# A change to a kernel

A Trainium2 kernel in Tile. Each change is traced through the code before it is run; then its result is given, and at the end why.

## The inputs

From the reference program:

~~~python
kernel_name = 'mk_gps_d4_gnn_r32_3acf6d'
~~~

The reference program's inputs, by name, type and shape:

~~~text
x: float32 [3125, 256]
src: int32 [50000]
dst: int32 [50000]
edge_weight: float32 [50000]
node_vec: float32 [3125]
L0_gnn_weight: float32 [256, 256]
L0_gnn_bias: float32 [256]
L0_mix_Wq: float32 [256, 256]
L0_mix_bq: float32 [256]
L0_mix_Wk: float32 [256, 256]
L0_mix_bk: float32 [256]
L0_mix_Wv: float32 [256, 256]
L0_mix_bv: float32 [256]
L0_mix_Wo: float32 [256, 256]
L0_mix_bo: float32 [256]
L0_mix_W1: float32 [256, 1024]
L0_mix_b1: float32 [1024]
L0_mix_W2: float32 [1024, 256]
L0_mix_b2: float32 [256]
L0_mix_ln1_g: float32 [256]
L0_mix_ln1_b: float32 [256]
L0_mix_ln2_g: float32 [256]
L0_mix_ln2_b: float32 [256]
L0_ffn_Wr: float32 [256, 8]
L0_ffn_br: float32 [8]
L0_ffn_W1: float32 [8, 256, 256]
L0_ffn_b1: float32 [8, 256]
L0_ffn_g1: float32 [8, 256]
L0_ffn_be1: float32 [8, 256]
L0_ffn_m1: float32 [8, 256]
L0_ffn_v1: float32 [8, 256]
L0_ffn_W2: float32 [8, 256, 256]
L0_ffn_b2: float32 [8, 256]
L0_ffn_g2: float32 [8, 256]
L0_ffn_be2: float32 [8, 256]
L0_ffn_m2: float32 [8, 256]
L0_ffn_v2: float32 [8, 256]
L0_ffn_Wo: float32 [8, 256, 256]
L0_ffn_bo: float32 [8, 256]
L1_gnn_W1: float32 [512, 256]
L1_gnn_a_src1: float32 [1, 4, 128]
L1_gnn_a_dst1: float32 [1, 4, 128]
L1_gnn_b1: float32 [512]
L1_gnn_W2: float32 [256, 512]
L1_gnn_a_src2: float32 [1, 1, 256]
L1_gnn_a_dst2: float32 [1, 1, 256]
L1_gnn_b2: float32 [256]
L1_mix_kln_weight: float32 [8, 1, 32]
L1_mix_kln_bias: float32 [8, 1, 32]
L1_mix_vln_weight: float32 [8, 1, 32]
L1_mix_vln_bias: float32 [8, 1, 32]
L1_ffn_Wr: float32 [256, 8]
L1_ffn_W1s: float32 [256, 1024]
L1_ffn_b1s: float32 [1024]
L1_ffn_W2s: float32 [1024, 256]
L1_ffn_b2s: float32 [256]
L1_ffn_W1p: float32 [8, 256, 1024]
L1_ffn_b1p: float32 [8, 1024]
L1_ffn_W2p: float32 [8, 1024, 256]
L1_ffn_b2p: float32 [8, 256]
L2_gnn_W1: float32 [256, 256]
L2_gnn_a_src1: float32 [4, 64]
L2_gnn_a_dst1: float32 [4, 64]
L2_gnn_b1: float32 [256]
L2_gnn_W2: float32 [256, 256]
L2_gnn_a_src2: float32 [1, 256]
L2_gnn_a_dst2: float32 [1, 256]
L2_gnn_b2: float32 [256]
L2_mix_t: float32 [4]
L2_mix_w_qkv: float32 [256, 384]
L2_mix_mem_kv: float32 [2, 4, 32, 4]
L2_mix_w_out: float32 [128, 256]
L2_mix_b_out: float32 [256]
L2_mix_g_out: float32 [256]
L2_mix_g_pre: float32 [256]
L2_ffn_attention_mask: float32 [8, 1, 1, 128]
L2_ffn_wr: float32 [256, 1]
L2_ffn_br: float32 [1]
L2_ffn_w1: float32 [256, 1024]
L2_ffn_b1: float32 [1024]
L2_ffn_w2: float32 [1024, 256]
L2_ffn_b2: float32 [256]
L3_gnn_gat_w: float32 [256, 256]
L3_gnn_gat_a_src: float32 [4, 64]
L3_gnn_gat_a_tgt: float32 [4, 64]
L3_gnn_gat_b: float32 [256]
L3_gnn_ln_local_g: float32 [256]
L3_gnn_ln_local_b: float32 [256]
L3_gnn_ln_global_g: float32 [256]
L3_gnn_ln_global_b: float32 [256]
L3_gnn_ln2_g: float32 [256]
L3_gnn_ln2_b: float32 [256]
L3_gnn_in_proj_w: float32 [512, 256]
L3_gnn_conv_w: float32 [256, 4]
L3_gnn_conv_b: float32 [256]
L3_gnn_x_proj_w: float32 [48, 256]
L3_gnn_dt_proj_w: float32 [256, 16]
L3_gnn_dt_proj_b: float32 [256]
L3_gnn_A_log: float32 [256, 16]
L3_gnn_D_param: float32 [256]
L3_gnn_out_proj_w: float32 [256, 256]
L3_gnn_wl: float32 [256, 256]
L3_gnn_wg: float32 [256, 256]
L3_gnn_ff1_w: float32 [512, 256]
L3_gnn_ff1_b: float32 [512]
L3_gnn_ff2_w: float32 [256, 512]
L3_gnn_ff2_b: float32 [256]
L3_mix_Wq: float32 [256, 256]
L3_mix_Wk: float32 [256, 256]
L3_mix_Wv: float32 [256, 256]
L3_mix_Wm: float32 [256, 256]
L3_mix_W1: float32 [512, 512]
L3_mix_W2: float32 [512, 256]
L3_mix_g1: float32 [256]
L3_mix_b1: float32 [256]
L3_mix_g2: float32 [256]
L3_mix_b2: float32 [256]
L3_ffn_gate_w: float32 [256, 8]
L3_ffn_gate_b: float32 [8]
L3_ffn_w1: float32 [8, 256, 1024]
L3_ffn_b1: float32 [8, 1024]
L3_ffn_w2: float32 [8, 1024, 256]
L3_ffn_b2: float32 [8, 256]
~~~

## The kernel

This version passes the check below. Parts that the changes do not touch are left out, as marked.

~~~python
from contextlib import ExitStack
from itertools import chain
import numpy as np
import concourse.bacc as bacc
import concourse.bass as bass
import concourse.tile as tile
from concourse import mybir
from concourse.bass_utils import run_bass_kernel_spmd
from concourse.masks import make_identity
F32 = mybir.dt.float32
BF16 = mybir.dt.bfloat16
I32 = mybir.dt.int32
# ... lines 13 to 15 left out
PSUM = bass.MemoryType.PSUM
DRAM = bass.MemoryType.DRAM
N = 3125
D = 256
E = 50000
P = 125
NT = N // P
# ... lines 23 to 25 left out
GW = GB * P
# ... lines 27 to 29 left out
WIN = 8
# ... lines 31 to 36 left out
SC = NB // P + 2
# ... lines 38 to 48 left out
MAXB = (2 * N + 8 * (BLK - 1)) // BLK
OFTEN = 29
CAP = 489
GROUPS = [(g, min(4, NT - g)) for g in range(0, NT, 4)]
# ... lines 53 to 65 left out
LISTS, LISTED = list_sizes()
LB = -(-LISTED // 128)
class Net:
    def __init__(self, tc, ins):
        self.tc, self.nc, self.ins = tc, tc.nc, ins
        self.flip = 0
    def pool(self, name, bufs=1, space=None, side=None):
# ... lines 73 to 78 left out
    def evac(self, out, in_):
        self.flip ^= 1
        if self.flip:
            self.nc.vector.tensor_copy(out, in_)
        else:
            self.nc.scalar.copy(out, in_)
# ... lines 85 to 147 left out
    def turn(self, psum, out, x, nt, chunks=KC, evac=None):
# ... lines 149 to 173 left out
    def begin(self, es):
# ... lines 175 to 178 left out
        self.ident = c.tile([128, 128], F32, name="ident")
        make_identity(nc, self.ident)
        self.X = c.tile([P, NT, D], F32, name="X")
# ... lines 182 to 187 left out
        self.earlier = c.tile([P, P], F32, name="earlier")
        nc.vector.tensor_scalar(self.earlier, self.diff, 0.0, None, op0=ALU.is_lt)
# ... lines 190 to 219 left out
    def marks(self, out, values, first, op=ALU.is_equal):
        p, k, w, _ = out.shape
# ... lines 222 to 233 left out
        self.sums = ExitStack()
# ... lines 235 to 254 left out
        self.tiles, self.places_in = q, r
# ... lines 256 to 261 left out
        ps = self.few.tile([128, 512], F32, name="few")
# ... lines 263 to 265 left out
            before = self.found2.tile([P, step // 2, TURNS + 1, 2], BF16, name="before")
# ... lines 267 to 275 left out
    def prepare_adjacency(self):
# ... lines 277 to 280 left out
        ps = self.few.tile([128, 512], F32, name="few")
# ... lines 282 to 298 left out
        more = self.dram.tile([2 * P, 2], F32, name="more")
        for k, (j0, j1, n, c, p) in enumerate(MORE):
# ... lines 301 to 309 left out
        at = tp.tile([P, SC], I32, name="at")
# ... lines 311 to 332 left out
                bank = self.banks.tile([128, 4, 128], F32, name="bank")
# ... lines 334 to 337 left out
        one = tp.tile([P, 1], F32, name="one")
        nc.vector.memset(one, 1.0)
        ps = self.few.tile([128, 512], F32, name="few")
# ... lines 341 to 361 left out
        ps = self.few.tile([128, 512], F32, name="few")
# ... lines 363 to 373 left out
    def prepare_lists(self):
# ... lines 375 to 387 left out
        at = tp.tile([128, LB], I32, name="l_at")
        nc.vector.tensor_copy(at, start)
# ... lines 390 to 392 left out
        for b in range(LB):
            self.gather(got[:, b].rearrange("p e k -> p (e k)"), self.records, at[:, b:b + 1])
# ... lines 395 to 412 left out
        bank = self.banks.tile([128, 4, 128], F32, name="bank")
        for k, what in enumerate((dest, held)):
            for b in range(LB):
                nc.tensor.transpose(bank[:, k * LB + b, :], what[:, b, :], self.ident)
# ... lines 417 to 424 left out
        one = tp.tile([128, 1], F32, name="l_one")
        nc.vector.memset(one, 1.0)
        ps = self.few.tile([128, 512], F32, name="few")
# ... lines 428 to 441 left out
    def edge_marks(self, pool, d, code, steps, place):
        nc = self.nc
        q0, n = LISTS[d]
        most = max(n for _, n in LISTS.values())
# ... lines 446 to 449 left out
        row = pool.tile([128, most * SLOT], BF16, name="l_row", bufs=2)
# ... lines 451 to 455 left out
    def fill_adjacency(self):
        nc = self.nc
        stretches = [(0, NB, 0)] + [(c * P + p, (j1 - j0) * n, k + 1)
                                    for k, (j0, j1, n, c, p) in enumerate(MORE)]
        marked = {}
        def marks_of(index):
            f, n, k = next(t for t in stretches if t[0] <= index < t[0] + t[1])
# ... lines 463 to 475 left out
        thick = max(j1 for _, j1, n, _, _ in MORE if n > 1)
        most = []
        for b0 in range(0, NB, CHUNK * BANK):
            n = min(CHUNK * BANK, NB - b0)
            block = self.blocks.tile([P, NT, CHUNK * BANK * FEW], F32, name="block")
            for j0 in range(b0, b0 + n, BANK):
                m = min(BANK, b0 + n - j0)
                bank = self.banks.tile([128, 4, 128], F32, name="bank")
                todo = [(j, j) for j in range(j0, j0 + m)]
                for f, t, k, c, p in MORE:
                    todo += [(j, c * P + p + (j - f) * k + i) for j in range(max(j0, f), min(j0 + m, t))
                             for i in range(k)]
                for i, (j, index) in enumerate(todo):
                    place, code = marks_of(index)
                    nc.tensor.matmul(bank[:P, j - j0, :P], place, code, start=(i == 0),
                                     stop=(i == len(todo) - 1), skip_group_check=True)
                o = (j0 - b0) * FEW
# ... lines 493 to 495 left out
            for part in (slice(0, EVEN), slice(EVEN, P)):
                stores.append(nc.sync.dma_start(rows[part, :, b0 * FEW:(b0 + n) * FEW],
                                                block[part, :, :n * FEW]))
            if b0 < thick:
                most.append(self.kept.tile([P, 1], F32, name=f"most{len(most)}"))
                nc.vector.tensor_reduce(most[-1], block[:, :, :min(n, thick - b0) * FEW], axis=AX.XY, op=ALU.max)
                if b0 + n >= thick:
# ... lines 503 to 505 left out
                    nc.tensor.transpose(ps[:1, :P], most[-1], self.ident[:P, :P])
# ... lines 507 to 511 left out
        self.apart(stores, "other destinations, or other sources")
    def any_adjacency(self):
        nc, tc = self.nc, self.tc
        with ExitStack() as es:
# ... lines 516 to 521 left out
            nc.sync.dma_start(si, self.ins["src"].rearrange("(p c) -> p c", p=P))
            nc.sync.dma_start(di, self.ins["dst"].rearrange("(p c) -> p c", p=P))
# ... lines 524 to 540 left out
            wt = ap.tile([P, (2 * WIN - 1) * P], F32, name="wt")
            nc.vector.memset(wt[:, :(WIN - 1) * P], 1.0)
            nc.vector.memset(wt[:, WIN * P:], 1024.0)
            mid = wt[:, (WIN - 1) * P:WIN * P]
            nc.vector.tensor_scalar(mid, self.diff, 0.0, 1024.0, op0=ALU.is_gt, op1=ALU.mult)
            nc.vector.tensor_add(mid, mid, self.earlier)
            sums = ap.tile([P, EC], F32, name="sums")
# ... lines 548 to 551 left out
            windows = [[] for _ in range(EC // WIN)]
            for c0 in range(0, EC, step):
                for w0 in range(c0, c0 + step, WIN):
                    ps = pp.tile([128, WIN // 4, 512], F32, name="ps_key")
                    for j in range(WIN):
                        nc.tensor.transpose(ps[:P, j // 4, j % 4 * P:(j % 4 + 1) * P],
                                            key[:, w0 + j:w0 + j + 1].to_broadcast([P, P]),
                                            self.ident[:P, :P])
                    for j in range(WIN):
                        scr = wp.tile([P, WIN // 4, 4 * P], F32, name="scr")
                        nc.vector.scalar_tensor_tensor(
                            scr, ps[:P, :, :4 * P], key[:, w0 + j:w0 + j + 1],
                            wt[:, (WIN - 1 - j) * P:(2 * WIN - 1 - j) * P].rearrange("p (b f) -> p b f", f=4 * P),
                            op0=ALU.is_equal, op1=ALU.mult, accum_out=sums[:, w0 + j:w0 + j + 1])
                cs = slice(c0, c0 + step)
# ... lines 567 to 570 left out
                for c in range(c0, c0 + step):
# ... lines 572 to 576 left out
                    if w < EC // WIN - 1:
                        for other in windows[w]:
                            tc.declare_no_dep(st.ins, other.ins, reason="cells of one window differ")
                    for other in windows[w - 1] if w else ():
                        tc.add_manual_dep(st.ins, other.ins.name, mybir.DependencyInfo(
# ... lines 582 to 584 left out
    def layer_input(self, pool=None, xn=None, xnt=None, pp=None):
# ... lines 586 to 588 left out
        with self.pool("li", 2) as wp, ExitStack() as es:
            pp = pp or es.enter_context(self.pool("li_ps", 4, PSUM))
            for g, n in GROUPS:
                self.normed(wp, xn[:, g:g + n, :], self.X[:, g:g + n, :], n, 1e-5, "li")
                self.turn(pp, xnt[:, :, g * P:(g + n) * P], xn[:, g:g + n, :], n)
# ... lines 594 to 604 left out
    def hidden_steps(self, psum, out, w1, xt, chunks, func, bias=None, scale=None):
        nt = xt[0].shape[-1]
        for f in range(chunks):
            ps = psum.tile([128, 512], F32, name="ps_hidden", tag="mm")
# ... lines 609 to 616 left out
    def outward_steps(self, psum, ht, w2, chunks, n, use, bias=None):
        for j0 in range(0, n, 2):
            ps = psum.tile([128, 512], F32, name="ps_out", tag="mm")
            for j in range(j0, min(j0 + 2, n)):
                y = ps[:P, (j - j0) * D:(j - j0 + 1) * D]
# ... lines 622 to 624 left out
            for j in range(j0, min(j0 + 2, n)):
                use(j, ps[:P, (j - j0) * D:(j - j0 + 1) * D])
            yield
    def attention_keys(self, wp, prefix, xnt, biased, banks):
        nc = self.nc
        kvs = wp.tile([128, KC, 132], F32, name="kvs")
        with ExitStack() as es:
# ... lines 632 to 636 left out
            for k, name in enumerate(("Wk", "Wv")):
                nc.sync.dma_start(wkv[:, :, k * D:(k + 1) * D],
                                  self.ins[prefix + name].rearrange("(c p) m -> p c m", p=128))
            more = []
            if biased:
# ... lines 642 to 646 left out
                more = [(ones, bkv)]
            acc = ap.tile([128, KC, 256], F32, name="kv")
            for i in range(NT):
                ps = pp.tile([128, 512], F32, name="ps_kv", tag="mm")
                self.product(ps[:P, :], [xnt[:, c, i * P:(i + 1) * P] for c in range(KC)] + [a for a, _ in more],
                             [wkv[:, c, :] for c in range(KC)] + [b for _, b in more])
# ... lines 653 to 668 left out
    def attention_queries(self, qp, pp, xs, wq, kvs, n):
# ... lines 670 to 682 left out
        self.turn(pp, att[:, :, :w], o[:, :n, :], n, evac=nc.scalar.copy)
# ... lines 684 to 700 left out
    def probabilities(self, pool, psum, xnt, wr, br=None, p=None, g=0, n=NT):
        nc = self.nc
        if p is None:
            p = pool.tile([P, NT, 8], F32, name="prob")
        ps = psum.tile([128, 512], F32, name="ps_router", tag="mm")
# ... lines 706 to 712 left out
        else:
            nc.vector.tensor_add(part, logits, br[:, None, :].to_broadcast([P, n, 8]))
        m = pool.tile([P, n], F32, name="prob_m")
        nc.vector.tensor_reduce(m, part, axis=AX.X, op=ALU.max)
        nc.vector.tensor_sub(part, part, m[:, :, None].to_broadcast([P, n, 8]))
        nc.scalar.activation(part, part, AF.Exp)
        nc.vector.tensor_reduce(m, part, axis=AX.X, op=ALU.add)
# ... lines 720 to 737 stand in the diff
        with ExitStack() as es:
            wp = es.enter_context(self.pool("m0_w"))
            kp = es.enter_context(self.pool("m0", 2))
            wo = self.weight(wp, "L0_mix_Wo")
            w1 = self.weight(wp, "L0_mix_W1")
            w2 = self.weight(wp, "L0_mix_W2")
            b1 = self.cols(wp, "L0_mix_b1")
            g1, c1, g2, c2 = (self.rows(wp, "L0_mix_" + k) for k in ("ln1_g", "ln1_b", "ln2_g", "ln2_b"))
            g1t, c1t = (wp.tile([128, KC], F32, name=k) for k in ("ln1_gt", "ln1_bt"))
            for t, k in ((g1t, "ln1_g"), (c1t, "ln1_b")):
                nc.sync.dma_start(t, self.ins["L0_mix_" + k].rearrange("(c p) -> p c", p=128))
            bo, b2 = (self.parts(wp, "L0_mix_" + k) for k in ("bo", "b2"))
# ... lines 750 to 756 left out
            def front(g, n, into):
# ... lines 758 to 771 left out
                self.turn(pp, att[:, :, :w], o[:, :n, :], n, evac=nc.scalar.copy)
# ... lines 773 to 780 left out
                yield from self.outward_steps(pp, att, wo, KC, n, first, (ones, bo))
# ... lines 782 to 793 left out
            yield from front(*GROUPS[0], got)
            for k, (g, n) in enumerate(GROUPS):
                w = n * P
                y = got.pop()
                more = front(*GROUPS[k + 1], got) if k + 1 < len(GROUPS) else iter(())
# ... lines 799 to 803 left out
                for work in (tail, more, tail, more):
                    next(work, None)
# ... lines 806 to 811 left out
                for f, _ in enumerate(self.hidden_steps(pp, h[:, :, :w], w1, [x1t[:, c, :w] for c in range(KC)], 8,
                                                        AF.Relu, b1)):
                    if f in (2, 4, 6, 7):
                        next(more, None)
                    yield
                self.through(more)
# ... lines 818 to 821 left out
        pre = pool.tile([P, NT], F32, name="pre")
        self.nc.vector.tensor_scalar(pre, self.outdeg, 1.0, None, op0=ALU.max)
        self.rsqrt(pool, pre, pre, "pre")
        return w, pre
    def l0_gnn_project(self, pool, xnt, w, pre, pp):
        nc = self.nc
        h = [pool.tile([P, NT, D + 1], BF16, name=f"h0{k}") for k in range(3)]
        with self.pool("g0p_k", 3) as kp:
            for k in range(3):
                nc.gpsimd.memset(h[k][:, :, D:D + 1], float(k == 0))
            for g, n in GROUPS:
# ... lines 833 to 843 left out
    def l0_rest(self, h, rest):
        nc = self.nc
        with ExitStack() as es:
# ... lines 847 to 849 left out
            for g in range(NG):
                acc = [pp.tile([128, 512], F32, name=f"rest{b}") for b in range(GB)]
                for s in range(NT):
# ... lines 853 to 856 left out
                    more = ap.tile([P, GW], BF16, name="rmore")
                    nc.vector.tensor_sub(more, a, few)
                    for b in range(GB):
                        for k in range(3):
                            nc.tensor.matmul(acc[b][:P, :D + 1], more[:, b * P:(b + 1) * P], h[k][:, s, :],
# ... lines 862 to 867 left out
    def l0_gnn(self, project, rest, xnt, tp):
        nc = self.nc
        with ExitStack() as es:
# ... lines 871 to 876 left out
            for g in range(NG):
# ... lines 878 to 903 left out
                for b0, n in ((0, 3), (3, 2)):
# ... lines 905 to 907 left out
                    self.turn(tp, xnt[:, :, i * P:(i + n) * P], x[:, :n, :], n)
# ... lines 909 to 914 left out
    def l0_ffn(self, lp, xnt, arrive):
        nc = self.nc
        pre = "L0_ffn_"
        with ExitStack() as es:
            sp = es.enter_context(self.pool("f0"))
            wp = es.enter_context(self.pool("f0_w", 2))
            kp = es.enter_context(self.pool("f0_k", 2))
            pp = es.enter_context(self.pool("f0_ps", 4, PSUM))
            wr = self.weight(sp, pre + "Wr")
            br = self.rows(sp, pre + "br")
            prob = sp.tile([P, NT, 8], F32, name="prob")
            turns = [[GROUPS[0]], [GROUPS[-1], GROUPS[1]]] + [[group] for group in GROUPS[2:-1]]
            def route(turn):
# ... lines 928 to 934 stand in the diff
                s = sp.tile(list(v.shape), F32, name="bn_s" + k)
                nc.vector.tensor_scalar(v, v, 1e-3, None, op0=ALU.add)
                self.rsqrt(sp, s, v, "bn" + k)
                nc.vector.tensor_mul(s, s, g)
                nc.vector.tensor_sub(b, b, m)
                nc.vector.tensor_mul(b, b, s)
                nc.vector.tensor_add(b, b, be)
# ... lines 942 to 945 left out
            tiles = iter(LISTS)
            beside = iter(())
            for turn in turns:
                for e in range(8):
                    w1 = self.weight(wp, pre + "W1", view=self.ins[pre + "W1"][e])
                    w2 = self.weight(wp, pre + "W2", view=self.ins[pre + "W2"][e])
                    wo = self.weight(wp, pre + "Wo", view=self.ins[pre + "Wo"][e])
                    ce = slice(e * KC, (e + 1) * KC)
                    for g, n in turn:
# ... lines 955 to 957 left out
                        self.hidden(pp, h1[:, :, :w], w1, [xnt[:, c, g * P:g * P + w] for c in range(KC)],
                                    KC, AF.Relu, bias[0][:, ce], scale[0][:, ce])
                        self.hidden(pp, h2[:, :, :w], w2, [h1[:, c, :w] for c in range(KC)],
                                    KC, AF.Relu, bias[1][:, ce], scale[1][:, ce])
                        def use(j, ps):
                            x = self.X[:, g + j, :]
                            nc.vector.scalar_tensor_tensor(x, ps, prob[:, g + j, e:e + 1], x,
# ... lines 965 to 972 stand in the diff
                        if d is not None:
                            self.edge_marks(mk, d, *needs)
                    if e == 5 and turn is not turns[-1]:
                        route(turns[turns.index(turn) + 1])
                self.through(beside)
                beside = chain.from_iterable(arrive(pp, g, n) for g, n in turn)
            self.through(beside)
    def layer0(self):
        over = ExitStack()
        with self.under_way:
# ... lines 983 to 985 left out
            for k, _ in enumerate(self.l0_mix(self.xnt0)):
                if k in (6, 18):
                    next(lists, None)
                for _ in range(2 if k >= NT and k % 3 else 1):
                    next(fill, None)
# ... lines 991 to 1014 left out
        ends = GROUPS[0][0], GROUPS[-2][0] + GROUPS[-2][1] - 1
# ... lines 1016 to 1037 left out
    def project_steps(self, pool, xnt, prefix, wname, heads, names, tag, listed=False, weights=None):
        nc = self.nc
        m = self.ins[prefix + wname].shape[-1]
# ... lines 1041 to 1067 left out
    def edge_max(self, mp, rp, pp, top, al, heads, loops):
        nc = self.nc
        for g in range(NG):
# ... lines 1071 to 1085 left out
            for h in range(heads):
                for b0 in range(0, GB, 3):
                    n = min(3, GB - b0)
                    ps = pp.tile([128, 512], F32, name="ps_run")
                    for b in range(n):
                        nc.tensor.transpose(ps[:P, b * P:(b + 1) * P],
                                            run[:, h, (b0 + b) * P:(b0 + b + 1) * P],
                                            self.ident[:P, :P])
# ... lines 1094 to 1108 left out
    def gat_sum(self, h, al, c, heads, width, loops, use, spare=2):
        nc = self.nc
        per = min(512 // (width + 1), heads)
        banks = -(-GB * heads // per)
        with ExitStack() as es:
# ... lines 1114 to 1124 left out
            for g in range(NG):
# ... lines 1126 to 1138 left out
                def logits(s):
                    a = ap.tile([P, GW], F32, name="a")
                    self.load_edges(a, self.adj_rows(), s, g)
                    if loops and s // GB == g:
                        blk = a[:, (s % GB) * P:(s % GB + 1) * P]
                        nc.gpsimd.tensor_add(blk, blk, self.ident[:P, :P])
# ... lines 1145 to 1167 left out
    def gat_spans(self, pool, al, heads, listed=False):
# ... lines 1169 to 1176 left out
        with self.pool("sp_ps", 2, PSUM) as pp:
            for k0 in range(0, 2 * heads, 4):
                n = min(4, 2 * heads - k0)
                ps = pp.tile([128, 512], F32, name="ps_ext", tag="mm")
                for j in range(n):
                    nc.tensor.transpose(ps[:P, j * P:(j + 1) * P],
                                        ext[:, k0 + j:k0 + j + 1].to_broadcast([P, P]), self.ident[:P, :P])
# ... lines 1184 to 1194 left out
    def gat(self, h, al, heads, width, loops, use, eps=0.0):
# ... lines 1196 to 1212 left out
    def gat_factors(self, sp, far, al, heads, out=None):
# ... lines 1214 to 1216 left out
        pre = sp.tile([P, NT, heads], F32, name="gpre")
# ... lines 1218 to 1220 left out
        nc.scalar.activation(pre, over, AF.Exp, scale=0.2)
        nc.scalar.activation(over if out is None else out, over, AF.Exp, scale=0.8)
# ... lines 1223 to 1228 left out
    def gat_lists(self, far, full, h, al, heads, width, loops, use, plan):
        nc = self.nc
        groups, first, batch, flight, piece = plan
        one = width + 1
# ... lines 1233 to 1235 left out
        per = min(512 // one, heads)
        begin = sum(n for _, n in groups)
        lists = {d: LISTS[d] for d in range(begin, NT)}
        most = max(n for _, n in lists.values())
        with ExitStack() as es:
            sp = es.enter_context(self.pool("gl"))
            over = full[:, :, cells:]
            mine, _, pre = self.gat_factors(sp, far, al, heads, over)
# ... lines 1244 to 1253 left out
            banks = max(-(-n * heads // per) for _, n in groups)
            table = self.dram.tile([N, cells + heads], F32, name=f"list_rows{heads}_{width}_{loops}")
            waiting, active, jobs = [], [], []
            def advance():
                for job in active[::-1]:
                    if next(job, self) is self:
                        active.remove(job)
                if waiting:
                    job = waiting.pop(0)
                    if next(job, self) is not self:
                        active.append(job)
                if jobs:
                    job = jobs.pop(0)
                    if next(job, self) is not self:
                        jobs.insert(1, job)
            def given(more):
                for job in more:
                    next(job)
                jobs.extend(more)
            def edges(s, i0, n):
                a = ap.tile([P, n * P], F32, name="a")
                self.halves(nc.sync, a, self.adj_rows()[s * P:(s + 1) * P, i0 * P:(i0 + n) * P])
                if loops and i0 <= s < i0 + n:
                    blk = a[:, (s - i0) * P:(s - i0 + 1) * P]
                    nc.vector.tensor_add(blk, blk, self.ident[:P, :P])
# ... lines 1279 to 1311 left out
            def by_tile(sums, j, i, den=None):
                ps = pp.tile([128, 512], F32, name="ps_sum", tag="mm")
                for k in range(sums.shape[1]):
                    nc.tensor.transpose(ps[:P, k * 128:(k + 1) * 128], sums[:, k, j * P:(j + 1) * P], self.ident)
# ... lines 1316 to 1368 left out
                x = op.tile([P, heads, one], F32, name="sums")
# ... lines 1370 to 1444 left out
            for k, (d, j0) in enumerate(batches):
# ... lines 1446 to 1470 left out
                at = marks[:, j0 % piece:j0 % piece + m, :]
# ... lines 1472 to 1487 left out
                        x = op.tile([128, pairs, P], F32, name="sums", bufs=3)
# ... lines 1489 to 1504 left out
    def gat_products(self, far, h, al, heads, width, loops, use):
        nc = self.nc
        per = min(512 // (width + 1), heads)
        banks = -(-GB * heads // per)
        with ExitStack() as es:
# ... lines 1510 to 1534 left out
            for g in range(NG):
# ... lines 1536 to 1542 left out
                for s in range(NT):
                    a = ap.tile([P, GW], F32, name="a")
                    self.load_edges(a, self.adj_rows(), s, g)
                    if loops and s // GB == g:
                        blk = a[:, (s % GB) * P:(s % GB + 1) * P]
                        nc.vector.tensor_add(blk, blk, self.ident[:P, :P])
# ... lines 1549 to 1567 left out
                for job in jobs:
                    next(job)
            while jobs:
                advance()
    def sums_by_feature(self, es, mine, over, h, weigh, heads, width, loops, use):
        nc = self.nc
        pairs = heads // 2
        most = max(n for _, n in COLUMNS) * P
# ... lines 1576 to 1580 left out
        pp = es.enter_context(self.pool("gf_ps", 2, PSUM))
        def tile_work(sums, j, i):
            js = slice(j * P, (j + 1) * P)
            ps = pp.tile([128, 512], F32, name="ps_sum", tag="mm")
            for k in range(pairs + 1):
                nc.tensor.transpose(ps[:P, k * 128:(k + 1) * 128], sums[:, k, js], self.ident)
# ... lines 1587 to 1591 left out
        def advance():
            for job in active[::-1]:
                if next(job, self) is self:
                    active.remove(job)
            if waiting:
                job = waiting.pop(0)
                if next(job, self) is not self:
                    active.append(job)
        for i0, n in COLUMNS:
# ... lines 1601 to 1610 left out
            for s in range(NT):
                a = ap.tile([P, most], F32, name="a")
                self.halves(nc.sync, a[:, :w], self.adj_rows()[s * P:(s + 1) * P, i0 * P:i0 * P + w])
                if loops and i0 <= s < i0 + n:
                    blk = a[:, (s - i0) * P:(s - i0 + 1) * P]
                    nc.vector.tensor_add(blk, blk, self.ident[:P, :P])
# ... lines 1617 to 1640 left out
            sums = op.tile([128, pairs + 1, most], F32, name="sums")
# ... lines 1642 to 1683 left out
    def outcome(steps):
        while True:
            try:
                next(steps)
# ... lines 1688 to 1690 left out
    def through(steps):
        for _ in steps or ():
            pass
    def elu(self, pool, x, tag, bufs=None):
# ... lines 1695 to 1701 left out
    def last_weights(self, pool, prefix, wide):
        chunks = wide // 128
        w2 = pool.tile([128, chunks, D + 2], F32, name="w2a")
        self.nc.sync.dma_start(w2[:, :, :D], self.ins[prefix + "W2"].rearrange("(c p) m -> p c m", p=128))
# ... lines 1706 to 1709 left out
    def gat_heads(self, weights, h, al, h2, al2, heads, width, loops, eps):
# ... lines 1711 to 1717 left out
        with ExitStack() as es:
            kp = es.enter_context(self.pool("tg_k", 2))
            nc.gpsimd.memset(h2[:, :, :, D:D + 1], 1.0)
            def use1(pp, i, acc, eps):
# ... lines 1722 to 1727 left out
                for k in range(chunks):
                    nc.tensor.transpose(ps[:, k * P:(k + 1) * P], x[:, k * 128:(k + 1) * 128],
                                        self.ident[:P, :P])
# ... lines 1731 to 1738 left out
    def gat_last(self, prefix, h2, al2, loops, eps, xn, xnt):
        nc = self.nc
        with ExitStack() as es:
# ... lines 1742 to 1745 left out
            def use2(pp, i, acc, eps):
# ... lines 1747 to 1753 left out
                if whole:
                    g = i // GB * GB
                    self.centred(kp, xn[:, g:g + GB, :], self.X[:, g:g + GB, :], GB, "li")
                    for b0, n in ((0, 3), (3, 2)):
                        yield
                        self.turn(pp, xnt[:, :, (g + b0) * P:(g + b0 + n) * P], xn[:, g + b0:g + b0 + n, :], n,
                                  evac=nc.scalar.copy)
# ... lines 1761 to 1764 left out
        pre = "L1_mix_"
# ... lines 1766 to 1770 left out
    def l1_arrive(self, pp, g, n, first, last, xnt, kp, acc, gains):
        nc = self.nc
        kw, kb, vw, vb = gains
        X, out = self.X[:, g:g + n, :], kp.tile([P, 4, D], F32, name="xn")[:, :n, :]
# ... lines 1775 to 1777 left out
        self.turn(pp, xnt[:, :, g * P:(g + n) * P], out, n)
# ... lines 1779 to 1807 left out
        for j in range(n):
            for c in range(KC):
                cs = slice(c * 128, (c + 1) * 128)
# ... lines 1811 to 1844 left out
    def l1_ffn(self, given):
        nc = self.nc
        pre = "L1_ffn_"
        with ExitStack() as es:
# ... lines 1849 to 1857 left out
            with ExitStack() as es2:
                ip = es2.enter_context(self.pool("f1_i"))
                wide = ip.tile([P, NT, D + 4], F32, name="XN")
                xn = wide[:, :, :D]
                xnt = ip.tile([128, KC, N], F32, name="XNT")
# ... lines 1863 to 1870 left out
                b1s = self.cols(ip, pre + "b1s")
                b2s = self.rows(ip, pre + "b2s")
                wr = self.weight(ip, pre + "Wr")
# ... lines 1874 to 1876 left out
                prob = self.probabilities(ip, pp, xnt, wr)
                rank = self.ranks(ip, prob)
# ... lines 1879 to 1882 left out
                    h = kp.tile([128, 8, 4 * P], F32, name="hs")
                    self.hidden(pp, h[:, :, :w], w1, [xnt[:, c, g * P:g * P + w] for c in range(KC)],
                                8, AF.Gelu, b1s)
                    return h
                ready = shared_hidden(*GROUPS[0])
                self.l1_route(ip, pp, prob, rank, put, wide[:, :, D + 1:], number, owner, filled)
                self.apart([self.scatter(rows, put[k][:, i:i + 1], wide[:, i, :])
# ... lines 1890 to 1902 stand in the diff
                other = ep.tile([P, MAXB, 2], F32, name="other")
                self.tc.keep_in_program_order(nc.vector.tensor_tensor(other, first, e, op=ALU.is_equal))
                nc.vector.tensor_mul(two[0], other, w0)
                nc.vector.tensor_scalar(other, other, 0.0, None, op0=ALU.is_equal)
                nc.vector.tensor_mul(w1_, other, w1_)
                nc.vector.tensor_add(two[0], two[0], w1_)
# ... lines 1909 to 1914 left out
                self.through(more)
# ... lines 1916 to 1918 left out
            def load(b):
# ... lines 1920 to 1925 left out
                for t, name in ((w1, "W1p"), (w2, "W2p")):
                    nc.sync.dma_start(t, self.ins[pre + name][bass.ds(e, 1)].rearrange(
                        "o (c p) m -> p (o c) m", p=128))
                nc.sync.dma_start(b1, self.ins[pre + "b1p"][bass.ds(e, 1)].rearrange("o p f -> p (o f)"))
                return x, w1, w2, b1
            def block(b, x, w1, w2, b1):
                xt = kp.tile([128, KC, BLK], F32, name="xbt")
                self.turn(pp, xt, x, 2, evac=nc.scalar.copy)
# ... lines 1934 to 1951 left out
            self.apart(stores, "rows of all pairs differ")
# ... lines 1953 to 1962 left out
    def l1_route(self, pool, psum, prob, rank, put, ends, number, owner, filled):
        nc = self.nc
        first = pool.tile([P, NT, 8], F32, name="first")
        both = pool.tile([P, NT, 8], F32, name="both")
        nc.vector.tensor_scalar(first, rank, 0.0, None, op0=ALU.is_equal)
        nc.vector.tensor_scalar(both, rank, 2.0, None, op0=ALU.is_lt)
        nc.vector.tensor_mul(prob, prob, both)
        total = pool.tile([P, NT], F32, name="total")
        nc.vector.tensor_reduce(total, prob, axis=AX.X, op=ALU.add)
        nc.vector.reciprocal(total, total)
        nc.vector.tensor_mul(prob, prob, total[:, :, None].to_broadcast([P, NT, 8]))
# ... lines 1974 to 1978 left out
        within = psum.tile([128, 512], F32, name="ps_within", tag="mm")
        whole = psum.tile([128, 512], F32, name="ps_whole", tag="mm")
# ... lines 1981 to 1989 left out
        more = pool.tile([P, 8, NT // 2 + 1], F32, name="more")
        nc.vector.tensor_tensor(more, off[:, NT, :, None].to_broadcast([P, 8, NT // 2 + 1]),
# ... lines 1992 to 1994 left out
        nc.vector.tensor_reduce(count, more, axis=AX.X, op=ALU.add)
# ... lines 1996 to 1998 left out
        turns = pool.tile([P, MAXB], F32, name="turns")
        nc.gpsimd.iota(turns, pattern=[[1, MAXB]], base=0, channel_multiplier=0,
                       allow_small_or_imprecise_dtypes=True)
        past = pool.tile([P, MAXB, 8], F32, name="past")
        nc.vector.tensor_tensor(past, turns[:, :, None].to_broadcast([P, MAXB, 8]),
# ... lines 2004 to 2015 left out
        nc.vector.tensor_mul(t, first, turns[:, None, :8].to_broadcast([P, NT, 8]))
        nc.vector.tensor_reduce(ends[:, :, 0], t, axis=AX.X, op=ALU.add)
        for k, chosen in enumerate((first, both)):
# ... lines 2019 to 2022 left out
            nc.vector.tensor_mul(t, prob, chosen)
# ... lines 2024 to 2039 left out
        pre = "L1_gnn_"
# ... lines 2041 to 2056 left out
    def l2_mix(self, ip, project):
        nc = self.nc
        pre = "L2_mix_"
        with ExitStack() as es:
            xn = ip.tile([P, NT, D], F32, name="XN")
            xnt = ip.tile([128, KC, N], F32, name="XNT")
# ... lines 2063 to 2068 left out
            nc.sync.dma_start(wout, self.ins[pre + "w_out"])
            gp = self.cols(wp, pre + "g_pre")
            bo = self.parts(wp, pre + "b_out")
# ... lines 2072 to 2075 left out
            nc.sync.dma_start(mem, self.ins[pre + "mem_kv"].rearrange("k h d m -> (h d) k m"))
# ... lines 2077 to 2083 left out
            def arrive(g, n):
# ... lines 2085 to 2098 left out
                self.turn(pp, xnt[:, :, g * P:(g + n) * P], out, n)
# ... lines 2100 to 2127 left out
            def projected(count):
                for _ in range(count):
                    try:
                        next(steps)
                    except StopIteration as end:
                        result.append(end.value)
            def turned(g, n, qv):
                self.turn(pp, qt[:, None, g * P:(g + n) * P], qv, n, 1)
            r = arrive(*GROUPS[0])
            projected(1)
            for i, (g, n) in enumerate(GROUPS):
                later = arrive(*GROUPS[i + 1]) if i + 1 < len(GROUPS) else None
# ... lines 2140 to 2150 left out
            nc.tensor.transpose(ps[:, :P], kmax[:, 0], self.ident[:P, :P])
# ... lines 2152 to 2155 left out
            nc.tensor.transpose(ps[:, :128], km[:, 0:1].to_broadcast([128, 128]), self.ident)
# ... lines 2157 to 2160 left out
            for t in range(2):
                ps = pp.tile([128, 512], F32, name="ps_mem", tag="mm")
                nc.tensor.transpose(ps[:4, :128], mem[:, t, :], self.ident)
# ... lines 2164 to 2169 left out
            for g, n in GROUPS:
# ... lines 2171 to 2180 left out
            nc.tensor.transpose(ps[:, :128], ctx, self.ident)
# ... lines 2182 to 2185 left out
            both = wp.tile([128, D], F32, name="both")
            nc.vector.tensor_copy(both, ps[:, :D])
            for g, n in GROUPS:
# ... lines 2189 to 2195 left out
                self.outward(pp, qt[:, None, g * P:(g + n) * P], both[:, None, :], 1, n, use, (ones, bo))
# ... lines 2197 to 2203 left out
    def places(self, pool, psum, rank, key, before):
        nc = self.nc
        row = pool.tile([P, NT, P], F32, name="place_row")
        self.spread(psum, [(row[:, g:g + n, :], [key[:, g + j:g + j + 1] for j in range(n)])
                           for g, n in GROUPS])
# ... lines 2209 to 2225 left out
    def l2_ffn(self, given):
        nc = self.nc
        pre = "L2_ffn_"
        with ExitStack() as es:
# ... lines 2230 to 2245 left out
            wt = sp.tile([P, NT], F32, name="wt")
            rank = sp.tile([P, NT], F32, name="rank")
            nc.vector.tensor_scalar(wt, ps[:P, :NT], br, None, op0=ALU.add)
            with self.pool("f2_p") as qp:
                self.places(qp, pp, rank, wt, ALU.is_gt)
            chosen = max(1, N // 2)
            chosen = chosen - 1 if chosen > 1 else 1
            nc.vector.scalar_tensor_tensor(wt, rank, float(chosen), wt, op0=ALU.is_lt, op1=ALU.mult)
# ... lines 2254 to 2267 left out
        pre = "L2_gnn_"
# ... lines 2269 to 2286 left out
        pre = "L3_mix_"
# ... lines 2288 to 2335 left out
        pre = "L3_gnn_"
# ... lines 2337 to 2389 left out
    def l3_mamba(self, xs, ys, beside):
        nc = self.nc
        pre = "L3_gnn_"
        S = 16
        with ExitStack() as es:
# ... lines 2395 to 2482 left out
                both = kp.tile([2 * S, 4 * P], F32, name="both", tag="low", bufs=1)
# ... lines 2484 to 2535 left out
            for k, (g, n) in enumerate(GROUPS):
# ... lines 2537 to 2539 left out
                more = first_part(*GROUPS[k + 1], now) if k + 1 < len(GROUPS) else iter(())
# ... lines 2541 to 2615 left out
    def peak(self, keep, pool, pk, al, heads):
        nc = self.nc
        far, near = self.gat_spans(keep, al, heads, True)
        K = PEAKS
# ... lines 2620 to 2627 left out
        both = pool.tile([P, NT, heads], F32, name="both", tag="pk_full")
        nc.vector.tensor_add(both, own, far[:, None, :heads].to_broadcast([P, NT, heads]))
        nc.vector.tensor_reduce(bound, both, axis=AX.X, op=ALU.max)
# ... lines 2631 to 2644 left out
        ps = bank()
# ... lines 2646 to 2652 left out
        sums = pool.tile([P, K + 1], F32, name="pk_sums")
# ... lines 2654 to 2660 left out
        ps = bank()
        nc.tensor.matmul(ps[:1, :K + 1], unit[:, :1], sums, start=True, stop=True)
        nc.tensor.matmul(ps[:K, 64:65], sums[:, :K], unit[:, :1], start=True, stop=True)
        row = pool.tile([1, K + 1], F32, name="pk_row")
        nc.vector.tensor_copy(row, ps[:1, :K + 1])
        at, column = pool.tile([1, K], I32, name="pk_at"), pool.tile([K, 1], I32, name="pk_col")
# ... lines 2667 to 2686 left out
        ps = bank()
# ... lines 2688 to 2695 left out
        ps = bank()
# ... lines 2697 to 2706 left out
    def apart(self, stores, reason):
# ... lines 2708 to 2710 left out
    def l3_join(self, rows, local, rank, ys, wide, xnt, lp, buf):
        nc = self.nc
        pre = "L3_gnn_"
        with ExitStack() as es:
# ... lines 2715 to 2730 left out
            def halves_of(g, n, y, xn):
# ... lines 2732 to 2737 left out
                at = kp.tile([128, KC, 4 * P], F32, name="at", bufs=3)
# ... lines 2739 to 2815 left out
    def l3_router(self, qp, lp, wide, xnt, buf):
        nc = self.nc
        pre = "L3_ffn_"
# ... lines 2819 to 2832 left out
        before = qp.tile([P, 8], F32, name="before")
        nc.vector.memset(before, 0.0)
        prob = qp.tile([P, NT, 8], F32, name="prob")
# ... lines 2836 to 2851 left out
            one, off = (qp.tile([P, n, 8], F32, name=k + str(t0)) for k in ("one", "off"))
# ... lines 2853 to 2889 left out
    def l3_ffn(self, buf, ybuf, lp):
        nc = self.nc
        pre = "L3_ffn_"
        with ExitStack() as es:
# ... lines 2894 to 2904 left out
            tiles = [min(P, CAP - r) for r in range(0, CAP, P)]
# ... lines 2906 to 2993 left out
def kernel(**inputs):
    nc = bacc.Bacc("TRN2", target_bir_lowering=False, num_devices=1)
    arrays, ins = {}, {}
    for name, a in layout(inputs).items():
        arrays[f"in_{name}"] = a
        ins[name] = nc.dram_tensor(f"in_{name}", a.shape, mybir.dt.from_np(a.dtype),
# ... lines 3000 to 3005 left out
~~~

## The check

Each version is built for the chip and then run in the instruction-level simulator with its race detector on. The run must end, and the outputs must be finite and agree with the reference within bounds. A version can fail by a data race, a semaphore race, a deadlock, NaN or inf, wrong values, a read of memory that it has not written, or a refusal by the build. The simulator fills memory that was never written with NaN and refuses most reads of bytes that still belong to an earlier tile. Tile gives a tile its slot at its first write; tiles of one tag take their slots in the order in which the code first writes them, while other ready work may be reordered; a deadlock over slots is found when the kernel is built.

## Change 1, to the kernel above

~~~diff
--- before.py
+++ after.py
@@ -720,18 +720,28 @@
         nc.vector.reciprocal(m, m)
         nc.vector.tensor_mul(part, part, m[:, :, None].to_broadcast([P, n, 8]))
         return p
-    def expert_bias(self, pool, psum, w, name, tiles):
-        nc = self.nc
-        b = pool.tile([8, D], F32, name=name)
-        nc.sync.dma_start(b, self.ins[name])
-        for i in tiles:
+    def expert_bias(self, pool, psum, w, name, groups):
+        nc = self.nc
+        b = pool.tile([32 * 3 + 8, D], F32, name=name)
+        for j in range(4):
+            nc.sync.dma_start(b[32 * j:32 * j + 8], self.ins[name])
+        apart = pool.tile([P, 4, 32], F32, name="wt_apart")
+        nc.gpsimd.memset(apart, 0.0)
+        for g, n in groups:
+            nc.vector.tensor_copy(apart[:, :n, :8], w[:, g:g + n, :])
             ps = psum.tile([128, 512], F32, name="ps_wt", tag="mm")
-            nc.tensor.transpose(ps[:8, :P], w[:, i, :], self.ident[:P, :P])
-            wt = pool.tile([8, P], F32, name="wt", bufs=2)
-            self.evac(wt, ps[:8, :P])
-            ps = psum.tile([128, 512], F32, name="ps_eb", tag="mm")
-            nc.tensor.matmul(ps[:P, :D], wt, b, start=True, stop=True)
-            nc.vector.tensor_add(self.X[:, i, :], self.X[:, i, :], ps[:P, :D])
+            nc.tensor.transpose(ps[:n * 32, :P], apart[:, :n, :].rearrange("p i e -> p (i e)"),
+                                self.ident[:P, :P])
+            wt = pool.tile([128, P], F32, name="wt", bufs=2)
+            self.evac(wt[:n * 32], ps[:n * 32, :P])
+            for j0 in range(0, n, 2):
+                m = min(2, n - j0)
+                ps = psum.tile([128, 512], F32, name="ps_eb", tag="mm")
+                for j in range(m):
+                    at = slice(32 * (j0 + j), 32 * (j0 + j) + 8)
+                    nc.tensor.matmul(ps[:P, j * D:(j + 1) * D], wt[at], b[at], start=True, stop=True)
+                x = self.X[:, g + j0:g + j0 + m, :]
+                nc.vector.tensor_add(x, x, ps[:P, :m * D].rearrange("p (i d) -> p i d", d=D))
             yield
     def l0_mix(self, xnt):
         nc = self.nc
@@ -928,7 +938,7 @@
                 for g, n in turn:
                     self.probabilities(kp, pp, xnt, wr, br, prob, g, n)
             route(turns[0])
-            more = self.expert_bias(sp, pp, prob, pre + "bo", [g + j for turn in turns for g, n in turn for j in range(n)])
+            more = self.expert_bias(sp, pp, prob, pre + "bo", [group for turn in turns for group in turn])
             scale, bias = [], []
             for k in ("1", "2"):
                 b, g, be, m, v = (self.cols(sp, pre + t + k) for t in ("b", "g", "be", "m", "v"))
@@ -965,8 +975,7 @@
                                                            op0=ALU.mult, op1=ALU.add)
                         self.outward(lp, h2, wo, KC, n, use)
                         if e == 1:
-                            for _ in range(n):
-                                next(more)
+                            next(more)
                     next(beside, None)
                     if e % 2:
                         d = next(tiles, None)
@@ -1890,13 +1899,15 @@
                             for i in range(NT) for k in range(2)], "all pairs' rows differ")
                 ends = ep.tile([P, 2 * MAXB, 4], F32, name="ends")
                 self.halves(nc.gpsimd, ends, rows[:, D:].rearrange("(q p) c -> p q c", p=P))
-                more = self.expert_bias(ip, pp, prob, pre + "b2p", range(NT))
+                more = self.expert_bias(ip, pp, prob, pre + "b2p", GROUPS)
                 for g, n in GROUPS:
                     h = ready if g == 0 else shared_hidden(g, n)
                     def use(j, ps):
                         x = self.X[:, g + j, :]
                         nc.vector.tensor_add(x, x, ps)
                     self.outward(pp, h, w2, 8, n, use)
+                    if g:
+                        next(more)
                 who, first, w0, w1_ = (ends[:, :, k].rearrange("p (b j) -> p b j", j=2) for k in range(4))
                 e = number[:, :, None].to_broadcast([P, MAXB, 2])
                 two = [t.rearrange("p (b j) -> p b j", j=2) for t in (part, own)]
~~~

### Trace

1. The hunks in order.
- Hunk 1 rewrites `expert_bias` from one tile per step to one group per step. `b` grows from [8, 256] to [104, 256] and is loaded four times. A new tile `apart` [125, 4, 32] is zeroed on GpSimd. One transpose goes into `ps_wt` (tag "mm"), `wt` grows to [128, 125], and two matmuls share each `ps_eb` bank, their operands starting at partitions 0, 32, 64, 96.
- Hunk 2 passes groups instead of tile indices in `l0_ffn`.
- Hunk 3 replaces `n` calls of `next(more)` with one call per group.
- Hunk 4 passes `GROUPS` in `l1_ffn` and adds `if g: next(more)` inside the shared-expert loop.

2. Step counts. NT = 3125 // 125 = 25, so `GROUPS` is (0,4), (4,4), (8,4), (12,4), (16,4), (20,4), (24,1).
- `turns` is [(0,4)], [(24,1), (4,4)], then (8,4), (12,4), (16,4), (20,4) singly: seven groups.
- `if e == 1: next(more)` stands inside `for g, n in turn`, so it runs once per group, seven times, in the order of `[group for turn in turns for group in turn]`. The generator yields seven times, so no `StopIteration` arises.
- In `l1_ffn`, `if g` gives six calls, for groups 0 to 20, each one group behind the loop. `self.through(more)` runs the seventh, (24,1).

3. Is `w` written before `tensor_copy(apart[:, :n, :8], w[:, g:g + n, :])` reads it?
- In `l0_ffn`, `route(turns[0])` precedes everything. Later turns are routed at `e == 5` of the turn before, ahead of their `e == 1`.
- In `l1_ffn` the reads move earlier, but `self.l1_route(ip, pp, prob, ...)` is traced before the loop, so the renormalised `prob` is what is read.
- `self.X` receives additions only in that loop, and their order changes rounding alone. Lines 1909 to 1914 are left out; they now see the bias of six groups already added, if they read `X` at all.

4. Unwritten bytes.
- `nc.gpsimd.memset(apart, 0.0)` covers all of `apart`, which lies in SBUF and is legal for GpSimd. Columns 8 to 31 of each slot stay zero.
- For n = 4 the transpose reads [125, 128] and writes `ps[:128, :125]`; `self.evac(wt[:128], ps[:128, :P])` reads exactly that.
- For n = 1 it reads [125, 32] and writes `ps[:32, :125]`; the matmul reads `wt[0:8]`.
- `b[at]` is 0:8, 32:40, 64:72, 96:104, the four ranges that the DMAs fill; 104 = 32·3 + 8 is the tile's height. The gaps of `b` are never read.
- The add reads `ps[:P, :m * D]`, both halves written for m = 2, the first for m = 1. Every read has its writer.

5. Values. Column `i*32 + e` of the flattened `apart` holds `w[p, g+i, e]`, so row `32*i + e` of `wt` is that weight across the 125 nodes. `wt[at].T @ b[at]` with `at` starting at `32 * (j0 + j)` is [125, 256] for tile `g + j0 + j`, stored at columns `j*256`. `x = self.X[:, g + j0:g + j0 + m, :]` meets it as "p (i d) -> p i d". For g = 8, j0 = 2: rows 64:72 go to tile 10, rows 96:104 to tile 11. The indices agree.

6. Two `start=True` matmuls in one bank. 2 × 256 fp32 is 2048 bytes, one bank. The second start clears written-bits, not data, and nothing accumulates onto the first half afterwards. The values would survive if the writes were ordered.

7. Operand legality. The Trainium skill, "TensorE: Matmul & The Clock Gate", states that the row of the tile position follows the start partition of `lhsT` and `rhs`, at 0, 32, 64 or 96, and the column follows the output's start partition. Here `wt[at]` and `b[at]` start together at one of those four, and the output starts at partition 0. The hardware rule as stated is met. The VectorE add has one PSUM input and one SBUF input. The evacuation spans partitions from 0.

8. Do the two matmuls of one `ps_eb` collide? First trip, `l0_ffn`, group (0,4), j0 = 0:
- j = 0: `at = slice(0, 8)`, K = 8, row tile at 0, output `ps[:125, 0:256]`.
- j = 1: `at = slice(32, 40)`, row tile at 32, output `ps[:125, 256:512]`.
- Both outputs lie in one PSUM tile, one bank, and all four quadrants of it.
- They are adjacent on TensorE. Both depend on the same `wt` evacuation and the same slot, their byte ranges are disjoint, and no line puts a wait between them. Tile gives two TensorE instructions in one bank queue order only.
- The TensorE page of step 7 states that matmuls on distinct row groups run concurrently, starting about 4 ns apart; they start and end in program order, yet overlap.
- The Trainium skill, "PSUM — Partial Sum Buffer", states that different row tiles cannot access one bank at the same time, that software must synchronise them, and that such writes raise the collision error from four fp32 columns upward. These write 256 columns each.
- In the old code every matmul had operands at partition 0 and a fresh `ps_eb`, read by VectorE before the slot was reused.
- The same pairing recurs at j0 = 2 (rows 64 and 96), for all six groups with n = 4, in both callers. Only (24,1) has a lone matmul.
This is an unordered pair of writes to one PSUM bank.

9. Slots. Tag "mm" in `f0_ps` has four buffers. One step takes three tiles: `ps_wt` is released after the evacuation, each `ps_eb` after its add, all traced within the step. Nothing is held across `yield`. `wt` has two buffers and is read only within its step. `apart` is one tile, and Tile orders each copy after the previous transpose's read. No cycle forms in `l0_ffn`. The buffer count of `pp` in `l1_ffn` is left out; the readers of each tile of `expert_bias` are traced before its next tile is first written, so even one slot would serve this step.

10. Space. `b` keeps 1 KiB per partition, `wt` keeps 500 bytes per buffer, and `apart` adds 4·32·4 = 512 bytes per caller. The total cannot be formed from the printed lines, and the growth is small.

11. Weighing. Counts, indices, initialisation and slots all close. The fault of step 8 is present in the instruction stream on every schedule, first at `e == 1` of turn 0 in `l0_ffn`, where row tiles 0 and 32 write the two halves of one bank back to back. A refusal over the offset operands has no support in the printed lines and ranks below. The forecast is a PSUM bank conflict, reported as a data race.

Verdict before the run: it fails with a data race (chance of passing: 14 in 100).

### Result

The version failed with a data race.

~~~text
PsumBankConflict: PSUM bank conflict (core 0): PE WRITE(ps_eb_14513) and the earlier PE WRITE(ps_eb_14513) both use PSUM bank 4, partitions 0-31, and nothing orders them: the earlier instruction is PE instruction #8033 and engine PE is only synchronized with PE instructions through #8024. PSUM collision: two Tensor Engine matmuls from different row tiles (stationary operands at SBUF partitions 0 and 32, tiling mode 32x128) write the same PSUM bank quadrant (partitions 0-124 and 0-124) without ordering. The PE array runs different row tiles of one tiling mode concurrently; on trn2 this is NRT error 1004 (PSUM_COLLISION) at 4 or more fp32 columns per matmul and silently wrong sums at 1-2 columns.
Prior Instruction I-14514 :  PE Matmult wait:S[DVE_49]>=2088 out=[dt.float32@ps_eb_14513_set:[[512, 125], [1, 256]]] in=[dt.float32@L0_ffn_bo_14501_set:[[256, 8], [1, 256]], dt.float32@wt_14511_set:[[125, 8], [1, 125]]] start_tensor_calc=True stop_tensor_calc=True tile_size=(32, 128) tile_position=(0, 0)  update:S[PE_49]++1
Current Instruction I-14515 :  PE Matmult wait:S[DMAHW0_49]>=1424 out=[dt.float32@ps_eb_14513_set+256:[[512, 125], [1, 256]]] in=[dt.float32@L0_ffn_bo_14501_set+8192:[[256, 8], [1, 256]], dt.float32@wt_14511_set+4000:[[125, 8], [1, 125]]] start_tensor_calc=True stop_tensor_calc=True tile_size=(32, 128) tile_position=(32, 0)  update:S[PE_49]++1
~~~

## Trying a fix

Step 8 found this: PE matmuls I-14514 and I-14515, stationary operands at partitions 0 and 32, write columns 0 and 256 of `ps_eb_14513`, bank 4, unordered. Each row tile needs its own `ps_eb`; the grouped transpose and evacuation can stay. No other printed place pairs row tiles.

~~~diff
--- before.py
+++ after.py
@@ -735,12 +735,10 @@
             wt = pool.tile([128, P], F32, name="wt", bufs=2)
             self.evac(wt[:n * 32], ps[:n * 32, :P])
-            for j0 in range(0, n, 2):
-                m = min(2, n - j0)
+            for j in range(n):
+                at = slice(32 * j, 32 * j + 8)
                 ps = psum.tile([128, 512], F32, name="ps_eb", tag="mm")
-                for j in range(m):
-                    at = slice(32 * (j0 + j), 32 * (j0 + j) + 8)
-                    nc.tensor.matmul(ps[:P, j * D:(j + 1) * D], wt[at], b[at], start=True, stop=True)
-                x = self.X[:, g + j0:g + j0 + m, :]
-                nc.vector.tensor_add(x, x, ps[:P, :m * D].rearrange("p (i d) -> p i d", d=D))
+                nc.tensor.matmul(ps[:P, :D], wt[at], b[at], start=True, stop=True)
+                x = self.X[:, g + j, :]
+                nc.vector.tensor_add(x, x, ps[:P, :D])
             yield
     def l0_mix(self, xnt):
~~~

Each matmul now writes a live tile of its own, and two live tiles never share a bank. A slot is reused only after the add that read it, so a later row tile is ordered behind the earlier one. A full group takes five "mm" tiles instead of three, each read before the next is written, and no space is added. The remaining risk is a fault in `l1_ffn` or in left-out lines that the first error hid. Chance of passing: 88 in 100.

The patched version passed the check.

The patched version builds, and in the simulator it ends without a race and with outputs within bounds; it was not run on a chip. The patch cures the fault by giving each row tile its own PSUM tile; no explicit wait is written, and Tile orders only the reuse of a slot. It gives up the shared bank and the one `tensor_add` per pair of tiles. In the forecast, "each read before the next is written" is true of the traced order only: with four buffers in `f0_ps`, a later matmul can write another slot before an earlier add has read its own.

## Why change 1 failed

The rule that decides the case is in the Trainium skill, "PSUM — Partial Sum Buffer": matmuls from different row tiles may not write one bank unsynchronised, disjoint columns or not. At 256 columns a chip would raise the collision error (not run). Before the change, one matmul per `ps_eb`, with its operands at partition 0, protected these lines: a reused slot was written only after the `tensor_add` that read it.

The trace in hindsight. Step 8 decided it, on the first trip in `l0_ffn`. Step 3 is wrong that `self.X` receives additions only in the shared-expert loop: by step 2, `self.through(more)` adds the bias of group (24,1) after it. This does not touch the verdict. The failing run settles step 7 and the refusal ranked in step 11: the build accepted offset operands. Step 3 left unprinted lines open, step 9 lacked the buffer count in `l1_ffn`, and step 10 could form no total. The patched version keeps `apart`, `b`, `wt` and the `next(more)` calls, so its pass of the check closes steps 3 and 10. It takes up to five "mm" tiles per step instead of three, so it does not test step 9's count; the failing version's own build does, since a deadlock over slots is found when the kernel is built and that version built and ran.

To carry over. When a change packs several small-K matmuls into one PSUM bank, compare the start partitions of their operands: matmuls from different row tiles (0, 32, 64, 96) of one tiling mode that write the same bank quadrant need separate banks, or a wait or an explicit drain that orders them, even where their output columns are disjoint.
